# A change to a kernel

A Trainium2 kernel in raw Bass. Each change is traced through the code before it is run; then its result is given, and at the end why.

## The inputs

From the reference program:

~~~python
kernel_name = 'mk_perceiver_d1_seqx_r8_4521a3'
~~~

The reference program's inputs, by name, type and shape:

~~~text
x: float32 [1, 128, 512]
ctx_4096: float32 [1, 2048, 512]
L0_xattn_Wq: float32 [512, 4096]
L0_xattn_Wk: float32 [512, 1024]
L0_xattn_Wv: float32 [512, 1024]
L0_xattn_Wo: float32 [4096, 512]
L0_xattn_q_norm_w: float32 [128]
L0_xattn_k_norm_w: float32 [128]
L0_attn_in_proj_w: float32 [10304, 512]
L0_attn_conv_weight: float32 [6144, 4]
L0_attn_conv_bias: float32 [6144]
L0_attn_dt_bias: float32 [64]
L0_attn_A_log: float32 [64]
L0_attn_D: float32 [64]
L0_attn_norm_weight: float32 [4096]
L0_attn_out_proj_w: float32 [512, 4096]
L0_ffn_weight: float32 [512, 512]
L0_ffn_bias: float32 [512]
L0_ffn_lora_A: float32 [3, 16, 512]
L0_ffn_lora_B: float32 [3, 512, 16]
L0_ffn_lora_start_indices: int32 [4]
~~~

## The kernel

This version passes the check below. Parts that the changes do not touch are left out, as marked.

~~~python
from contextlib import ExitStack
import numpy as np
import concourse.bass as bass
from concourse import mybir
F32 = mybir.dt.float32
F32R = mybir.dt.float32r
I32 = mybir.dt.int32
ALU = mybir.AluOpType
ACT = mybir.ActivationFunctionType
AX = mybir.AxisListType
P = 128
Q = 128
CTX = 2048
KV = CTX + Q
DM = 512
DC = DM // P
HD = 128
HEADS, GROUPS = 32, 8
HPG = HEADS // GROUPS
TILES = KV // P
CHUNK = 512
CHUNKS = CTX // CHUNK
PARTS = CHUNKS + 1
SCORE_BANKS = 7
KT_BATCH = 4
KT_BATCHES = -(-TILES // KT_BATCH)
KN_SLOTS = 2 * KT_BATCH
RMS_EPS = 1e-6
MH, MP, MN, MG = 64, 64, 128, 8
MI = MH * MP
GW = MI // MG
GH = MH // MG
CONV = MI + 2 * MG * MN
TAPS = 4
XBC_TILES = CONV // P
X_TILES = MI // P
BLK = 512
XBC_BLKS, GATE_BLKS = CONV // BLK, MI // BLK
TPB = BLK // P
LN_EPS = 1e-5
ADAPTERS, RANK = 3, 16
AR = ADAPTERS * RANK
def perceiver_program(nc, x, ctx_t, wq, wkv, wo, q_norm, k_norm, w_xbc, w_gate, w_dt, conv_w, conv_b,
                      dt_bias, a_log, d_skip, norm_w, w_out, ffn_w, ffn_b, lora_a, lora_b, starts, picks, out):
    st = ExitStack()
    with st:
        def sem(name):
            return st.enter_context(nc.semaphore(name))
        def sb(name, shape, dt=F32):
            return st.enter_context(nc.sbuf_tensor(name, shape, dt))
# ... lines 51 to 57 left out
        zero1 = sb("zero1", [P, 1])
        qkw = sb("qkw", [P, 4])
        bank = [st.enter_context(nc.psum_tensor(f"bank{n}", [P, 512], F32)) for n in range(8)]
        at = ExitStack()
        def asb(name, shape, dt=F32):
            return at.enter_context(nc.sbuf_tensor(name, shape, dt))
        kv_hi = asb("kv_hi", [P, DC, KV], F32R)
        kv_lo = asb("kv_lo", [P, DC, KV], F32R)
# ... lines 66 to 70 left out
        wkv_raw = asb("wkv_raw", [P, DC, 2 * HD])
        wkv_hi = asb("wkv_hi", [P, DC, 2 * HD], F32R)
        wkv_lo = asb("wkv_lo", [P, DC, 2 * HD], F32R)
        wx_raw = asb("wx_raw", [P, 4, DM])
        wx_hi = asb("wx_hi", [P, 4, DM], F32R)
        wx_lo = asb("wx_lo", [P, 4, DM], F32R)
        qt_hi = asb("qt_hi", [P, HPG * Q], F32R)
        qt_lo = asb("qt_lo", [P, HPG * Q], F32R)
        q_raw = asb("q_raw", [P, HPG, HD])
# ... lines 80 to 82 left out
        o_hi = asb("o_hi", [P, HPG * Q], F32R)
        o_lo = asb("o_lo", [P, HPG * Q], F32R)
# ... lines 85 to 110 left out
        after = sb("after", [P, P])
# ... lines 112 to 139 left out
        small_in = sem("small_in")
        ctx_in = [sem(f"ctx_in{n}") for n in range(CHUNKS)]
        wkv_in = sem("wkv_in")
        wx_in = sem("wx_in")
# ... lines 144 to 150 left out
        xt_hi_ok = sem("xt_hi_ok")
        xt_lo_ok = sem("xt_lo_ok")
        wkv_hi_ok = sem("wkv_hi_ok")
        wkv_ok = sem("wkv_ok")
        wx_hi_ok = sem("wx_hi_ok")
        wx_ok = sem("wx_ok")
        last_scores = sem("last_scores")
        scores = sem("scores")
        part_max_ok = sem("part_max_ok")
# ... lines 160 to 163 left out
        q_done = sem("q_done")
# ... lines 165 to 173 left out
        kv_done = sem("kv_done")
# ... lines 175 to 188 left out
        wo_done = sem("wo_done")
# ... lines 190 to 228 left out
        ffn_done = sem("ffn_done")
        fin_ok = sem("fin_ok")
        out_done = sem("out_done")
        LOOPED = GROUPS - 1
        SMALL2, FFN_LOADS = 7, 6
        N_BLKS = XBC_BLKS + GATE_BLKS
        W_OUT_AT = N_BLKS % 8
        N_SC = HPG * CHUNKS
        N_EX = HPG * PARTS
        PIECE = 512
        block = st.enter_context(nc.Block())
        q_bank, out_bank, key_bank = bank[2], bank[6], bank[7]
        def exp_bank(j):
            return bank[j % 2]
        def kv_bank(j):
            return bank[3 + j % 3]
        def wo_bank(h):
            return bank[5 + h % 2]
        def exps_before(n):
            return n // CHUNKS * PARTS + n % CHUNKS + 1
        def batch_tiles(b):
            return range(KT_BATCH * b, min(KT_BATCH * b + KT_BATCH, TILES))
        @block.sync
        def _(sp):
            sp.dma_start(res[:, :], x).then_inc(x_in, 16)
            sp.dma_start(qkw[:, 0:1], q_norm).then_inc(small_in, 16)
            sp.dma_start(qkw[:, 1:2], k_norm).then_inc(small_in, 16)
            sp.dma_start(wkv_raw[:, :, :], wkv[0]).then_inc(wkv_in, 16)
            for n in range(CHUNKS):
                sp.dma_start(probs[:, :, n * CHUNK:(n + 1) * CHUNK], ctx_t[:, :, n * CHUNK:(n + 1) * CHUNK])\
                    .then_inc(ctx_in[n], 16)
                if n == 0:
                    sp.dma_start(wx_raw[:, :, :], wq[0]).then_inc(wx_in, 16)
            def load_next_projections(i):
                sp.wait_ge(wkv_ok, i + 1)
                sp.dma_start(wkv_raw[:, :, :], wkv[bass.ds(i + 1, 1)].rearrange("g p c n -> p (g c) n")).then_inc(wkv_in, 16)
                sp.wait_ge(wx_ok, i * 2 + 1)
                sp.dma_start(wx_raw[:, :, :], wq[bass.ds(i + 1, 1)].rearrange("g p c n -> p (g c) n")).then_inc(wx_in, 16)
                sp.wait_ge(wx_ok, i * 2 + 2)
                sp.dma_start(wx_raw[:, :, :], wo[bass.ds(i, 1)].rearrange("g p c n -> p (g c) n")).then_inc(wx_in, 16)
            with sp.Fori(0, LOOPED) as i:
                load_next_projections(i)
            sp.wait_ge(wx_ok, 2 * LOOPED + 1)
            sp.dma_start(wx_raw[:, :, :], wo[LOOPED]).then_inc(wx_in, 16)
            sp.wait_ge(kv_done, TILES * GROUPS)
            w_blocks = [w_xbc[n] for n in range(XBC_BLKS)] + [w_gate[n] for n in range(GATE_BLKS)]
            for n in range(8):
                sp.dma_start(w_in[n][:, :, :], w_blocks[n]).then_inc(w_in_in[n], 16)
            sp.wait_ge(res_ok, HPG * GROUPS + 1)
            for dst, src in ((wdt[:, :, :], w_dt), (cw[:, :, :], conv_w), (cb[:, :], conv_b),
                             (dtb[:, :], dt_bias.broadcast_to([P, MH])), (alog[:, :], a_log.broadcast_to([P, MH])),
                             (dskip[:, :], d_skip.broadcast_to([P, MH]))):
                sp.dma_start(dst, src).then_inc(small2_in, 16)
            sp.dma_start(gate[:, :], norm_w.broadcast_to([P, MI])).then_inc(small2_in, 16)
            for dst, src in ((lw[:, :, :], ffn_w), (la[:, :, :], lora_a), (lb[:, :], lora_b),
                             (lbias[:, :], ffn_b.broadcast_to([P, DM])), (lst[:, :], starts.broadcast_to([AR, 4])),
                             (lrow[:, :], picks)):
                sp.dma_start(dst, src).then_inc(ffn_in, 16)
            for n in range(8, len(w_blocks)):
                sp.wait_ge(blk_done, n - 7)
                sp.dma_start(w_in[n % 8][:, :, :], w_blocks[n]).then_inc(w_in_in[n % 8], 16)
            for g in range(MG):
                sp.wait_ge(blk_done, N_BLKS - 8 + g + 1)
                sp.dma_start(w_in[(W_OUT_AT + g) % 8][:, :, :], w_out[g]).then_inc(w_out_in[g], 16)
            sp.wait_ge(fin_ok, 1)
            sp.dma_start(out, fin[:, :]).then_inc(out_done, 16)
            sp.wait_ge(out_done, 16)
        @block.gpsimd
        def _(pool):
            steps = [0]
            def link(ins):
                steps[0] += 1
                ins.then_inc(pool_step, 1)
                pool.wait_ge(pool_step, steps[0])
            nc.gpsimd.memset(neghalf[:, :], -0.5).then_inc(const_ok, 1)
            nc.gpsimd.memset(zero1[:, :], 0.0).then_inc(const_ok, 1)
            nc.gpsimd.memset(rms_eps[:, :], RMS_EPS).then_inc(const_ok, 1)
            nc.gpsimd.memset(inv_hd[:, :], 1.0 / HD).then_inc(const_ok, 1)
            link(nc.gpsimd.memset(ident[:, :], 0.0))
            nc.gpsimd.affine_select(out=ident[:, :], in_=ident[:, :], compare_op=ALU.not_equal, fill=1.0, base=0,
                                    pattern=[[-1, P]], channel_multiplier=1).then_inc(const_ok, 1)
            pool.wait_ge(const_ok, 5)
            def layernorm_root(n):
                pool.wait_ge(ln_var, n)
                nc.gpsimd.tensor_tensor(rstd[:, :], mv[:, 1:2], neghalf[:, 0:1], ALU.pow).then_inc(ln_rs, 1)
            def weights_lo(hi_ready, count, raw, hi, lo, done, cols):
                pool.wait_ge(hi_ready, count)
                r, h, l = (t[:, :, :].rearrange("p c n -> p (c n)") for t in (raw, hi, lo))
                for at_ in range(0, cols, PIECE):
                    s = slice(at_, at_ + PIECE)
                    last = nc.gpsimd.tensor_tensor(l[:, s], r[:, s], h[:, s], ALU.subtract)
                last.then_inc(done, 1)
            def key_root(p, j):
                pool.wait_ge(k_ms_ok, p * TILES + (j + 1))
                nc.gpsimd.tensor_tensor(k_rs[:, j:j + 1], k_ms[:, j:j + 1], rms_eps[:, 0:1], ALU.add).then_inc(k_rs_ok, 1)
                pool.wait_ge(k_rs_ok, p * (2 * TILES) + (2 * j + 1))
                nc.gpsimd.tensor_tensor(k_rs[:, j:j + 1], k_rs[:, j:j + 1], neghalf[:, 0:1], ALU.pow).then_inc(k_rs_ok, 1)
            def query_root(p):
                pool.wait_ge(q_ms_ok, p + 1)
                nc.gpsimd.tensor_tensor(q_rs[:, :], q_ms[:, :], inv_hd[:, :], ALU.mult).then_inc(q_rs_ok, 1)
                pool.wait_ge(q_rs_ok, p * 3 + 1)
                nc.gpsimd.tensor_tensor(q_rs[:, :], q_rs[:, :], rms_eps[:, :], ALU.add).then_inc(q_rs_ok, 1)
                pool.wait_ge(q_rs_ok, p * 3 + 2)
                nc.gpsimd.tensor_tensor(q_rs[:, :], q_rs[:, :], neghalf[:, 0:HPG], ALU.pow).then_inc(q_rs_ok, 1)
            layernorm_root(1)
            weights_lo(wkv_hi_ok, 1, wkv_raw, wkv_hi, wkv_lo, wkv_ok, DC * 2 * HD)
            weights_lo(wx_hi_ok, 1, wx_raw, wx_hi, wx_lo, wx_ok, 4 * DM)
            for j in range(TILES):
                key_root(0, j)
                if j == 8:
                    query_root(0)
            def group(i, more):
                if more:
                    weights_lo(wx_hi_ok, i * 2 + 2, wx_raw, wx_hi, wx_lo, wx_ok, 4 * DM)
                    weights_lo(wkv_hi_ok, i + 2, wkv_raw, wkv_hi, wkv_lo, wkv_ok, DC * 2 * HD)
                    for j in range(TILES):
                        key_root(i + 1, j)
                        if j == 2:
                            query_root(i + 1)
                        if j in (7, 9, 11, 13):
                            k = (j - 7) // 2
                            pool.wait_ge(wx_hi_ok, i * 2 + 3)
                            part = nc.gpsimd.tensor_tensor(wx_lo[:, k, :], wx_raw[:, k, :], wx_hi[:, k, :], ALU.subtract)
                            if k == 3:
                                part.then_inc(wx_ok, 1)
                else:
                    weights_lo(wx_hi_ok, i * 2 + 2, wx_raw, wx_hi, wx_lo, wx_ok, 4 * DM)
            with pool.Fori(0, LOOPED) as i:
                group(i, True)
            group(LOOPED, False)
            pool.wait_ge(res_ok, HPG * GROUPS + 1)
            link(nc.gpsimd.memset(after[:, :], 1.0))
            link(nc.gpsimd.memset(upto[:, :], 1.0))
# ... lines 362 to 390 left out
        def _(act):
            def hi_part(dst, src, done):
                nc.scalar.activation(dst, src, ACT.Copy).then_inc(done, 1)
            def key_squares(p, j):
                act.wait_ge(kv_done, p * TILES + (j + 1))
                if not (isinstance(p, int) and j == 0):
                    act.wait_ge(k_ms_ok, p * TILES + j)
                nc.scalar.activation(junk[:, :], kv_bank(j)[:, 0:HD], ACT.Square, scale=HD ** -0.5,
                                     accum_out=k_ms[:, j:j + 1]).then_inc(k_ms_ok, 1)
            def values_hi(j):
                hi_part(v_hi[:, j, :], kv_bank(j)[:, HD:2 * HD], v_hi_ok)
            def keys_hi(p, b):
                t = batch_tiles(b)
                act.wait_ge(k_tp, p * KT_BATCHES + (b + 1))
                hi_part(kt_hi[:, t.start * P:t.stop * P], key_bank[:, 0:len(t) * P], kt_hi_ok)
            def queries_raw(p):
                act.wait_ge(q_done, p + 1)
                nc.scalar.activation(q_raw[:, :, :].rearrange("p h d -> p (h d)"), q_bank[:, :], ACT.Copy)\
                    .then_inc(q_raw_ok, 1)
            def queries_hi(p):
                act.wait_ge(qt_ok, p + 1)
                hi_part(qt_hi[:, :], q_tmp[:, :, :].rearrange("p h d -> p (h d)"), qt_hi_ok)
            def exps_hi(i, j):
                act.wait_ge(p_tp, i * TILES + (j + 1))
                if j >= 2:
                    act.wait_ge(pv_done, i * TILES + (j - 1))
                hi_part(pt_hi[j % 2][:, :], exp_bank(j)[:, :], pt_hi_ok)
            act.wait_ge(ctx_in[0], 16)
            hi_part(kv_hi[:, :, 0:CHUNK], probs[:, :, 0:CHUNK], ctx_hi_ok)
            act.wait_ge(ln_tp, 1)
            hi_part(kv_hi[:, :, CTX:KV], bank[0][:, :].rearrange("p (c n) -> p c n", c=DC), xt_hi_ok)
            for n in range(1, CHUNKS):
                act.wait_ge(ctx_in[n], 16)
                hi_part(kv_hi[:, :, n * CHUNK:(n + 1) * CHUNK], probs[:, :, n * CHUNK:(n + 1) * CHUNK], ctx_hi_ok)
            for j in range(TILES):
# ... lines 426 to 430 left out
                    keys_hi(0, (j - 6) // KT_BATCH)
                if j == 14:
                    queries_hi(0)
            keys_hi(0, 3)
            keys_hi(0, 4)
            def group(i, more):
                for h in range(HPG):
                    act.wait_ge(max_ok, i * HPG + (h + 1))
                    for c in range(PARTS):
                        if c < CHUNKS:
                            src, dst = bank[(CHUNKS * h + c) % SCORE_BANKS][:, :], probs[:, h, c * CHUNK:(c + 1) * CHUNK]
                        else:
                            src, dst = key_bank[:, h * P:(h + 1) * P], probs[:, h, CTX:KV]
                        nc.scalar.activation(dst, src, ACT.Exp, bias=neg_max[:, h:h + 1],
                                             accum_out=part_sum[:, h, c:c + 1]).then_inc(exp_ok, 1)
                if more:
                    queries_raw(i + 1)
                exps_hi(i, 0)
                if more:
                    key_squares(i + 1, 0)
                for j in range(TILES):
                    if j + 1 < TILES:
                        exps_hi(i, j + 1)
                        if more:
                            key_squares(i + 1, j + 1)
                    act.wait_ge(pv_done, i * TILES + (j + 1))
                    if j + 1 == TILES:
                        hi_part(o_hi[:, :], out_bank[:, :], o_hi_ok)
                    if more:
                        values_hi(j)
                        if j == 7:
                            queries_hi(i + 1)
                        if j in (5, 9, 13):
                            keys_hi(i + 1, (j - 5) // KT_BATCH)
                if more:
                    keys_hi(i + 1, 3)
                    keys_hi(i + 1, 4)
            with act.Fori(0, LOOPED) as i:
                group(i, True)
            group(LOOPED, False)
            act.wait_ge(ln_tp, 2)
            nc.scalar.activation(xnt[:, :, :].rearrange("p c n -> p (c n)"), bank[0][:, :], ACT.Copy).then_inc(xnt_ok, 1)
            act.wait_ge(small2_in, 16 * SMALL2)
# ... lines 474 to 478 left out
            def last_tap(n):
                act.wait_ge(blk_done, n + 1)
                if n >= 2:
                    act.wait_ge(conv_ok, n - 1)
                for t in range(TPB):
                    k = TPB * n + t
                    last = nc.scalar.activation(cacc[n % 2][:, t, :], bank[2 + n % 2][:, t * P:(t + 1) * P], ACT.Identity,
                                                scale=cw[:, k, TAPS - 1:TAPS], bias=cb[:, k:k + 1])
                last.then_inc(tap0_ok, 1)
            def conv_silu(n):
                act.wait_ge(taps_ok, n + 1)
                if n < GATE_BLKS:
                    if n >= 2:
                        act.wait_ge(x_tp, n - 1)
                    dst = xc_t[n % 2][:, :, :]
                else:
                    dst = bc_t[:, TPB * (n - GATE_BLKS):TPB * (n - GATE_BLKS + 1), :]
                nc.scalar.activation(dst, cacc[n % 2][:, :, :], ACT.Silu).then_inc(conv_ok, 1)
            def x_back(n):
                act.wait_ge(x_tp, n + 1)
                nc.scalar.activation(xs[:, n * BLK:(n + 1) * BLK], bank[4 + n % 2][:, :], ACT.Copy).then_inc(xs_ok, 1)
# ... lines 500 to 534 left out
        def _(dve):
            steps = [0]
            def link(ins):
                steps[0] += 1
                ins.then_inc(dve_step, 1)
                dve.wait_ge(dve_step, steps[0])
            def lo_part(dst, src, hi, done):
                nc.vector.tensor_tensor(dst, src, hi, ALU.subtract).then_inc(done, 1)
            def layernorm(n):
                link(nc.vector.bn_stats(stats[:, :], res[:, :]))
                link(nc.vector.bn_aggr(mv[:, :], stats[:, :]))
                nc.vector.tensor_scalar(mv[:, 1:2], mv[:, 1:2], LN_EPS, None, ALU.add).then_inc(ln_var, 1)
                dve.wait_ge(ln_rs, n)
                nc.vector.tensor_scalar(xn[:, :], res[:, :], mv[:, 0:1], rstd[:, 0:1], ALU.subtract, ALU.mult)\
                    .then_inc(ln_out, 1)
            def weights_hi(raw, hi, done):
                nc.vector.tensor_copy(hi[:, :, :], raw[:, :, :]).then_inc(done, 1)
            def keys_normed(p, j):
                dve.wait_ge(k_rs_ok, p * (2 * TILES) + (2 * j + 2))
                if j >= KN_SLOTS:
                    dve.wait_ge(k_tp, p * KT_BATCHES + (j // KT_BATCH - 1))
                nc.vector.tensor_scalar(kn[:, j % KN_SLOTS, :], kv_bank(j)[:, 0:HD], k_rs[:, j:j + 1], None, ALU.mult)\
                    .then_inc(kn_ok, 1)
            def values_lo(p, j):
                dve.wait_ge(v_hi_ok, p * TILES + (j + 1))
                lo_part(v_lo[:, j, :], kv_bank(j)[:, HD:2 * HD], v_hi[:, j, :], v_lo_ok)
            def keys_lo(p, b):
                t = batch_tiles(b)
                s = slice(t.start * P, t.stop * P)
                dve.wait_ge(kt_hi_ok, p * KT_BATCHES + (b + 1))
                lo_part(kt_lo[:, s], key_bank[:, 0:len(t) * P], kt_hi[:, s], kt_lo_ok)
            def queries_squares(p):
                dve.wait_ge(q_raw_ok, p + 1)
                nc.vector.tensor_tensor(q_tmp[:, :, :], q_raw[:, :, :], q_raw[:, :, :], ALU.mult).then_inc(q_sq_ok, 1)
                dve.wait_ge(q_sq_ok, p + 1)
                nc.vector.tensor_reduce(q_ms[:, :], q_tmp[:, :, :], AX.X, ALU.add).then_inc(q_ms_ok, 1)
            def queries_normed(p):
                dve.wait_ge(q_rs_ok, p * 3 + 3)
                nc.vector.tensor_tensor(q_tmp[:, :, :], q_raw[:, :, :], q_rs[:, :].unsqueeze(2).broadcast_to([P, HPG, HD]),
                                        ALU.mult).then_inc(qn_ok, 1)
            def queries_weighted(p):
                dve.wait_ge(q_tp, p + 1)
                nc.vector.tensor_scalar(q_tmp[:, :, :].rearrange("p h d -> p (h d)"), q_bank[:, :], qkw[:, 2:3], None,
                                        ALU.mult).then_inc(qt_ok, 1)
            def queries_lo(p):
                dve.wait_ge(qt_hi_ok, p + 1)
                lo_part(qt_lo[:, :], q_tmp[:, :, :].rearrange("p h d -> p (h d)"), qt_hi[:, :], qt_lo_ok)
            def exps_lo(i, j):
                dve.wait_ge(pt_hi_ok, i * TILES + (j + 1))
                lo_part(pt_lo[j % 2][:, :], exp_bank(j)[:, :], pt_hi[j % 2][:, :], pt_lo_ok)
# ... lines 585 to 587 left out
            layernorm(1)
            dve.wait_ge(small_in, 32)
            link(nc.vector.tensor_scalar(qkw[:, 2:3], qkw[:, 0:1], qkw[:, 1:2], float(HD) ** -0.5, ALU.mult, ALU.mult))
            dve.wait_ge(wkv_in, 16)
            weights_hi(wkv_raw, wkv_hi, wkv_hi_ok)
            dve.wait_ge(xt_hi_ok, 1)
            lo_part(kv_lo[:, :, CTX:KV], bank[0][:, :].rearrange("p (c n) -> p c n", c=DC), kv_hi[:, :, CTX:KV], xt_lo_ok)
            for n in range(CHUNKS):
                s = slice(n * CHUNK, (n + 1) * CHUNK)
                dve.wait_ge(ctx_hi_ok, n + 1)
                lo_part(kv_lo[:, :, s], probs[:, :, s], kv_hi[:, :, s], ctx_lo_ok)
                if n == 0:
                    dve.wait_ge(wx_in, 16)
                    weights_hi(wx_raw, wx_hi, wx_hi_ok)
            for j in range(TILES):
                values_lo(0, j)
                if j == 5:
# ... lines 605 to 618 left out
            def chunk_maximum(i, n):
                dve.wait_ge(scores, i * N_SC + (n + 1))
                nc.vector.tensor_reduce(part_max[:, n // CHUNKS, n % CHUNKS:n % CHUNKS + 1], bank[n % SCORE_BANKS][:, :],
                                        AX.X, ALU.max).then_inc(part_max_ok, 1)
            def latents_maxima(i):
                dve.wait_ge(last_scores, i + 1)
                nc.vector.tensor_reduce(part_max[:, :, CHUNKS], key_bank[:, :].rearrange("p (h n) -> p h n", h=HPG),
                                        AX.X, ALU.max).then_inc(part_max_ok, 1)
            def head_maximum(i, h):
                dve.wait_ge(part_max_ok, i * (N_SC + 1) + (CHUNKS * (h + 1) + 1))
                nc.vector.tensor_reduce(neg_max[:, h:h + 1], part_max[:, h, :], AX.X, ALU.max, negate=True)\
                    .then_inc(max_ok, 1)
            for c in range(CHUNKS):
                chunk_maximum(0, c)
            latents_maxima(0)
            head_maximum(0, 0)
            def group(i, more):
                if more:
                    dve.wait_ge(wx_in, i * 32 + 32)
                    dve.wait_ge(q_done, i + 1)
                    dve.wait_ge(wo_done, i * HPG + 1)
                    weights_hi(wx_raw, wx_hi, wx_hi_ok)
                for h in range(1, HPG):
                    for c in range(CHUNKS):
                        chunk_maximum(i, CHUNKS * h + c)
                    head_maximum(i, h)
                    if h == 1 and more:
                        dve.wait_ge(wkv_in, i * 16 + 32)
                        dve.wait_ge(kv_done, i * TILES + TILES)
                        weights_hi(wkv_raw, wkv_hi, wkv_hi_ok)
                exps_lo(i, 0)
                for j in range(TILES):
                    if j + 1 < TILES:
                        exps_lo(i, j + 1)
                    if j == 2:
                        dve.wait_ge(exp_ok, i * N_EX + N_EX)
                        nc.vector.tensor_reduce(row_sum[:, :], part_sum[:, :, :], AX.X, ALU.add).then_inc(sum_ok, 1)
                        dve.wait_ge(sum_ok, i + 1)
                        nc.vector.reciprocal(inv_sum[:, :], row_sum[:, :]).then_inc(inv_ok, 1)
# ... lines 658 to 660 left out
                    if more:
# ... lines 662 to 668 left out
                            queries_weighted(i + 1)
                        if j == 8:
                            queries_lo(i + 1)
                        if j in (5, 9, 13):
                            keys_lo(i + 1, (j - 5) // KT_BATCH)
                    if j == 7:
                        if more:
                            dve.wait_ge(q_done, i + 2)
                            dve.wait_ge(wx_in, i * 32 + 48)
                        else:
                            dve.wait_ge(wo_done, i * HPG + 1)
                            dve.wait_ge(wx_in, i * 32 + 32)
                        weights_hi(wx_raw, wx_hi, wx_hi_ok)
                if more:
                    keys_lo(i + 1, 3)
                    for c in range(CHUNKS - 1):
                        chunk_maximum(i + 1, c)
                    keys_lo(i + 1, 4)
                    chunk_maximum(i + 1, CHUNKS - 1)
                    latents_maxima(i + 1)
                    head_maximum(i + 1, 0)
                for h in range(HPG):
                    dve.wait_ge(wo_done, i * HPG + (h + 2))
                    dve.wait_ge(res_ok, i * HPG + (h + 1))
                    if h == 0:
                        dve.wait_ge(inv_ok, i + 1)
                    nc.vector.scalar_tensor_tensor(out=res[:, :], in0=wo_bank(h)[:, :], scalar=inv_sum[:, h:h + 1],
                                                   in1=res[:, :], op0=ALU.mult, op1=ALU.add).then_inc(res_ok, 1)
            with dve.Fori(0, LOOPED) as i:
                group(i, True)
            group(LOOPED, False)
            dve.wait_ge(res_ok, HPG * GROUPS + 1)
            layernorm(2)
            dve.wait_ge(small2_in, 16 * SMALL2)
            dve.wait_ge(dt_done, 1)
            X, NA, E, U, L, T = (sp_t[:, k, :] for k in range(6))
            nc.vector.tensor_tensor(X, bank[1][:, 0:MH], dtb[:, :], ALU.add).then_inc(sp_dve, 1)
            dve.wait_ge(sp_dve, 1)
            nc.vector.scalar_tensor_tensor(out=NA, in0=X, scalar=-1.0, in1=X, op0=ALU.mult, op1=ALU.min).then_inc(sp_dve, 1)
# ... lines 708 to 742 left out
            def segments(g):
                if g >= 2:
                    dve.wait_ge(seg_done, 2 * (g - 1))
                nc.vector.tensor_tensor(seg[g % 2][:, :, :], a_dt[:, g * GH:(g + 1) * GH].unsqueeze(2).broadcast_to([P, GH, P]),
                                        after[:, :].unsqueeze(1).broadcast_to([P, GH, P]), ALU.mult).then_inc(seg_ok, 1)
# ... lines 748 to 786 left out
        def _(pe):
            def split_product(dst, a_hi, a_lo, b_hi, b_lo, start, stop):
                nc.tensor.matmul(dst, a_hi, b_hi, start=start, stop=False)
                nc.tensor.matmul(dst, a_hi, b_lo, start=False, stop=False)
                return nc.tensor.matmul(dst, a_lo, b_hi, start=False, stop=stop)
            def rows_transposed(n):
                pe.wait_ge(ln_out, n)
                for c in range(DC):
                    last = nc.tensor.transpose(bank[0][:, c * P:(c + 1) * P], xn[:, c * P:(c + 1) * P], ident[:, :])
                last.then_inc(ln_tp, 1)
            def queries():
                for c in range(DC):
                    last = split_product(q_bank[:, :], kv_hi[:, c, CTX:KV], kv_lo[:, c, CTX:KV], wx_hi[:, c, :], wx_lo[:, c, :],
                                         c == 0, c == DC - 1)
                last.then_inc(q_done, 1)
            def queries_transposed(p):
                pe.wait_ge(qn_ok, p + 1)
                for h in range(HPG):
                    last = nc.tensor.transpose(q_bank[:, h * P:(h + 1) * P], q_tmp[:, h, :], ident[:, :])
                last.then_inc(q_tp, 1)
            def keys_values(p, j):
                if j >= 3:
                    pe.wait_ge(v_lo_ok, p * TILES + (j - 2))
                    pe.wait_ge(kn_ok, p * TILES + (j - 2))
                t = slice(j * P, (j + 1) * P)
                for c in range(DC):
                    last = split_product(kv_bank(j)[:, 0:2 * HD], kv_hi[:, c, t], kv_lo[:, c, t], wkv_hi[:, c, :], wkv_lo[:, c, :],
                                         c == 0, c == DC - 1)
                last.then_inc(kv_done, 1)
            def keys_transposed(p, b):
                t = batch_tiles(b)
                pe.wait_ge(kn_ok, p * TILES + t.stop)
                if b >= 1:
                    pe.wait_ge(kt_lo_ok, p * KT_BATCHES + b)
                for k, j in enumerate(t):
                    last = nc.tensor.transpose(key_bank[:, k * P:(k + 1) * P], kn[:, j % KN_SLOTS, :], ident[:, :])
                last.then_inc(k_tp, 1)
# ... lines 824 to 826 left out
            for j in range(TILES):
                if j == 0:
                    pe.wait_ge(wkv_ok, 1)
                if j < CTX // P and j % (CHUNK // P) == 0:
                    pe.wait_ge(ctx_lo_ok, j // (CHUNK // P) + 1)
                if j == TILES - 1:
                    pe.wait_ge(xt_lo_ok, 1)
                if j == 4:
                    pe.wait_ge(wx_ok, 1)
                    pe.wait_ge(xt_lo_ok, 1)
                    queries()
                if j == 13:
# ... lines 839 to 844 left out
            def chunk_scores(i, n):
                h, c = n // CHUNKS, n % CHUNKS
                s, k = slice(h * P, (h + 1) * P), slice(c * CHUNK, (c + 1) * CHUNK)
                split_product(bank[n % SCORE_BANKS][:, :], qt_hi[:, s], qt_lo[:, s], kt_hi[:, k], kt_lo[:, k], True, True)\
                    .then_inc(scores, 1)
            def latents_scores(p):
                pe.wait_ge(kt_lo_ok, p * KT_BATCHES + KT_BATCHES)
                for h in range(HPG):
                    s = slice(h * P, (h + 1) * P)
                    last = split_product(key_bank[:, s], qt_hi[:, s], qt_lo[:, s], kt_hi[:, CTX:KV], kt_lo[:, CTX:KV], True, True)
                last.then_inc(last_scores, 1)
# ... lines 856 to 861 left out
            def group(i, more):
# ... lines 863 to 882 left out
                        pe.wait_ge(exp_ok, i * N_EX + exps_before(n - SCORE_BANKS))
                    chunk_scores(i, n)
                if more:
                    pe.wait_ge(wx_ok, i * 2 + 2)
                    pe.wait_ge(exp_ok, i * N_EX + exps_before(9))
                    queries()
                    pe.wait_ge(wkv_ok, i + 2)
                    pe.wait_ge(exp_ok, i * N_EX + exps_before(10))
                    keys_values(i + 1, 0)
# ... lines 892 to 895 left out
                for j in range(TILES):
# ... lines 897 to 902 left out
                    pe.wait_ge(pt_lo_ok, i * TILES + (j + 1))
                    split_product(out_bank[:, :], v_hi[:, j, :], v_lo[:, j, :], pt_hi[j % 2][:, :], pt_lo[j % 2][:, :],
                                  j == 0, j == TILES - 1).then_inc(pv_done, 1)
                    if more and j + 2 < TILES:
                        keys_values(i + 1, j + 2)
                if more:
                    keys_transposed(i + 1, 3)
                    pe.wait_ge(qt_lo_ok, i + 2)
                    for c in range(CHUNKS):
                        if c == 3:
                            keys_transposed(i + 1, 4)
                            pe.wait_ge(v_lo_ok, i * TILES + (2 * TILES - 1))
                            pe.wait_ge(kn_ok, i * TILES + (2 * TILES - 1))
                        chunk_scores(i + 1, c)
                    latents_scores(i + 1)
                pe.wait_ge(wx_ok, i * 2 + (3 if more else 2))
                pe.wait_ge(o_lo_ok, i + 1)
                for h in range(HPG):
                    s = slice(h * P, (h + 1) * P)
                    if h >= 2:
                        pe.wait_ge(res_ok, i * HPG + h)
                    split_product(wo_bank(h)[:, :], o_hi[:, s], o_lo[:, s], wx_hi[:, h, :], wx_lo[:, h, :], True, True)\
                        .then_inc(wo_done, 1)
            with pe.Fori(0, LOOPED) as i:
                group(i, True)
            group(LOOPED, False)
            def product(dst, lhs, rhs):
                for c in range(DC):
                    last = nc.tensor.matmul(dst, lhs(c), rhs(c), start=c == 0, stop=c == DC - 1)
                return last
# ... lines 933 to 936 left out
            def x_transposed(n):
                pe.wait_ge(conv_ok, n + 1)
                if n >= 2:
                    pe.wait_ge(xs_ok, n - 1)
                for t in range(TPB):
                    last = nc.tensor.transpose(bank[4 + n % 2][:, t * P:(t + 1) * P], xc_t[n % 2][:, t, :], ident[:, :])
                last.then_inc(x_tp, 1)
# ... lines 944 to 1016 left out
def kernel(**inputs):
    from concourse import bacc
    from concourse.bass_utils import run_bass_kernel_spmd
    def a(name):
        return np.asarray(inputs[name])
    def chunks(m):
        return np.ascontiguousarray(m.reshape(-1, P, m.shape[1]).transpose(1, 0, 2))
    def column_blocks(m, width):
        return np.ascontiguousarray(m.reshape(m.shape[0] // P, P, -1, width).transpose(2, 1, 0, 3))
# ... lines 1026 to 1054 left out
    for name, v in arrays.items():
        given[f"in_{name}"] = np.ascontiguousarray(v)
        args.append(nc.dram_tensor(f"in_{name}", v.shape, mybir.dt.from_np(v.dtype), kind="ExternalInput").ap())
    args.append(nc.dram_tensor("layer_out", (Q, DM), F32, kind="ExternalOutput").ap())
# ... lines 1059 to 1062 left out
~~~

## The check

Each version is built for the chip and then run in the instruction-level simulator with its race detector on. The run must end, and the outputs must be finite and agree with the reference within bounds. A version can fail by a data race, a semaphore race, a deadlock, NaN or inf, wrong values, a read of memory that it has not written, or a refusal by the build. The simulator fills memory that was never written with NaN and refuses most reads of bytes that still belong to an earlier tile. The race detector takes semaphore waits and drains, with what follows from them, as order. Queue order serves between TensorE's matmuls and transposes, except in the row-tile case below; on another engine it does not order a compute instruction's write after an earlier compute instruction's read, whatever the distance. It also counts as data races, when nothing orders them, two engines on one PSUM bank and 32-partition quadrant, reads included; two matmuls from different row tiles of one tiling mode into one bank and quadrant; and two Pool instructions in which different Q7 cores both read or both write the same 16 partitions, the cores being counted from each operand's start partition. A wait on an engine's compute instruction covers its earlier compute instructions. Most reads of SBUF or PSUM bytes last written under another tensor's name are refused, padding included.

## Change 1, to the kernel above

~~~diff
--- before.py
+++ after.py
@@ -72,8 +72,10 @@
         wkv_hi = asb("wkv_hi", [P, DC, 2 * HD], F32R)
         wkv_lo = asb("wkv_lo", [P, DC, 2 * HD], F32R)
         wx_raw = asb("wx_raw", [P, 4, DM])
-        wx_hi = asb("wx_hi", [P, 4, DM], F32R)
-        wx_lo = asb("wx_lo", [P, 4, DM], F32R)
+        wq_hi = asb("wq_hi", [P, 4, DM], F32R)
+        wq_lo = asb("wq_lo", [P, 4, DM], F32R)
+        wo_hi = asb("wo_hi", [P, 4, DM], F32R)
+        wo_lo = asb("wo_lo", [P, 4, DM], F32R)
         qt_hi = asb("qt_hi", [P, HPG * Q], F32R)
         qt_lo = asb("qt_lo", [P, HPG * Q], F32R)
         q_raw = asb("q_raw", [P, HPG, HD])
@@ -152,8 +154,10 @@
         xt_lo_ok = sem("xt_lo_ok")
         wkv_hi_ok = sem("wkv_hi_ok")
         wkv_ok = sem("wkv_ok")
-        wx_hi_ok = sem("wx_hi_ok")
-        wx_ok = sem("wx_ok")
+        wq_hi_ok = sem("wq_hi_ok")
+        wq_ok = sem("wq_ok")
+        wo_hi_ok = sem("wo_hi_ok")
+        wo_ok = sem("wo_ok")
         last_scores = sem("last_scores")
         scores = sem("scores")
         part_max_ok = sem("part_max_ok")
@@ -229,7 +233,7 @@
         ffn_done = sem("ffn_done")
         fin_ok = sem("fin_ok")
         out_done = sem("out_done")
-        LOOPED = GROUPS - 1
+        LOOPED = GROUPS - 2
         SMALL2, FFN_LOADS = 7, 6
         N_BLKS = XBC_BLKS + GATE_BLKS
         W_OUT_AT = N_BLKS % 8
@@ -251,25 +255,34 @@
         @block.sync
         def _(sp):
             sp.dma_start(res[:, :], x).then_inc(x_in, 16)
-            sp.dma_start(qkw[:, 0:1], q_norm).then_inc(small_in, 16)
-            sp.dma_start(qkw[:, 1:2], k_norm).then_inc(small_in, 16)
             sp.dma_start(wkv_raw[:, :, :], wkv[0]).then_inc(wkv_in, 16)
             for n in range(CHUNKS):
                 sp.dma_start(probs[:, :, n * CHUNK:(n + 1) * CHUNK], ctx_t[:, :, n * CHUNK:(n + 1) * CHUNK])\
                     .then_inc(ctx_in[n], 16)
                 if n == 0:
                     sp.dma_start(wx_raw[:, :, :], wq[0]).then_inc(wx_in, 16)
-            def load_next_projections(i):
-                sp.wait_ge(wkv_ok, i + 1)
-                sp.dma_start(wkv_raw[:, :, :], wkv[bass.ds(i + 1, 1)].rearrange("g p c n -> p (g c) n")).then_inc(wkv_in, 16)
-                sp.wait_ge(wx_ok, i * 2 + 1)
-                sp.dma_start(wx_raw[:, :, :], wq[bass.ds(i + 1, 1)].rearrange("g p c n -> p (g c) n")).then_inc(wx_in, 16)
-                sp.wait_ge(wx_ok, i * 2 + 2)
-                sp.dma_start(wx_raw[:, :, :], wo[bass.ds(i, 1)].rearrange("g p c n -> p (g c) n")).then_inc(wx_in, 16)
+                    sp.dma_start(qkw[:, 0:1], q_norm).then_inc(small_in, 16)
+                    sp.dma_start(qkw[:, 1:2], k_norm).then_inc(small_in, 16)
+            sp.wait_ge(wq_ok, 1)
+            sp.dma_start(wx_raw[:, :, :], wq[1]).then_inc(wx_in, 16)
+            def load(dst, src, g, done):
+                src = src[g] if isinstance(g, int) else src[bass.ds(g, 1)].rearrange("g p c n -> p (g c) n")
+                sp.dma_start(dst[:, :, :], src).then_inc(done, 16)
+            def group(i, more, more_q):
+                if more:
+                    sp.wait_ge(wkv_ok, i + 1)
+                    load(wkv_raw, wkv, i + 1, wkv_in)
+                    sp.wait_ge(wq_ok, i + 2)
+                else:
+                    sp.wait_ge(wo_ok, i)
+                load(wx_raw, wo, i, wx_in)
+                if more_q:
+                    sp.wait_ge(wo_ok, i + 1)
+                    load(wx_raw, wq, i + 2, wx_in)
             with sp.Fori(0, LOOPED) as i:
-                load_next_projections(i)
-            sp.wait_ge(wx_ok, 2 * LOOPED + 1)
-            sp.dma_start(wx_raw[:, :, :], wo[LOOPED]).then_inc(wx_in, 16)
+                group(i, True, True)
+            group(LOOPED, True, False)
+            group(LOOPED + 1, False, False)
             sp.wait_ge(kv_done, TILES * GROUPS)
             w_blocks = [w_xbc[n] for n in range(XBC_BLKS)] + [w_gate[n] for n in range(GATE_BLKS)]
             for n in range(8):
@@ -311,13 +324,20 @@
             def layernorm_root(n):
                 pool.wait_ge(ln_var, n)
                 nc.gpsimd.tensor_tensor(rstd[:, :], mv[:, 1:2], neghalf[:, 0:1], ALU.pow).then_inc(ln_rs, 1)
-            def weights_lo(hi_ready, count, raw, hi, lo, done, cols):
-                pool.wait_ge(hi_ready, count)
-                r, h, l = (t[:, :, :].rearrange("p c n -> p (c n)") for t in (raw, hi, lo))
-                for at_ in range(0, cols, PIECE):
-                    s = slice(at_, at_ + PIECE)
-                    last = nc.gpsimd.tensor_tensor(l[:, s], r[:, s], h[:, s], ALU.subtract)
-                last.then_inc(done, 1)
+            def flat(t):
+                return t[:, :, :].rearrange("p c n -> p (c n)")
+            def split_wkv(p):
+                pool.wait_ge(wkv_in, p * 16 + 16)
+                pool.wait_ge(kv_done, p * TILES)
+                r, h, l = flat(wkv_raw), flat(wkv_hi), flat(wkv_lo)
+                nc.gpsimd.tensor_tensor(h, r, zero1[:, 0:1].broadcast_to([P, DC * 2 * HD]), ALU.add).then_inc(wkv_hi_ok, 1)
+                pool.wait_ge(wkv_hi_ok, p + 1)
+                nc.gpsimd.tensor_tensor(l, r, h, ALU.subtract).then_inc(wkv_ok, 1)
+            def lo_quarter(hi_ok, count, k, hi, lo, done):
+                pool.wait_ge(hi_ok, count + (k + 1))
+                part = nc.gpsimd.tensor_tensor(lo[:, k, :], wx_raw[:, k, :], hi[:, k, :], ALU.subtract)
+                if k == 3:
+                    part.then_inc(done, 1)
             def key_root(p, j):
                 pool.wait_ge(k_ms_ok, p * TILES + (j + 1))
                 nc.gpsimd.tensor_tensor(k_rs[:, j:j + 1], k_ms[:, j:j + 1], rms_eps[:, 0:1], ALU.add).then_inc(k_rs_ok, 1)
@@ -331,31 +351,30 @@
                 pool.wait_ge(q_rs_ok, p * 3 + 2)
                 nc.gpsimd.tensor_tensor(q_rs[:, :], q_rs[:, :], neghalf[:, 0:HPG], ALU.pow).then_inc(q_rs_ok, 1)
             layernorm_root(1)
-            weights_lo(wkv_hi_ok, 1, wkv_raw, wkv_hi, wkv_lo, wkv_ok, DC * 2 * HD)
-            weights_lo(wx_hi_ok, 1, wx_raw, wx_hi, wx_lo, wx_ok, 4 * DM)
+            for k in range(4):
+                lo_quarter(wq_hi_ok, 0, k, wq_hi, wq_lo, wq_ok)
             for j in range(TILES):
                 key_root(0, j)
                 if j == 8:
                     query_root(0)
-            def group(i, more):
+                if j >= 13:
+                    lo_quarter(wq_hi_ok, 4, j - 13, wq_hi, wq_lo, wq_ok)
+            def group(i, more, more_q):
                 if more:
-                    weights_lo(wx_hi_ok, i * 2 + 2, wx_raw, wx_hi, wx_lo, wx_ok, 4 * DM)
-                    weights_lo(wkv_hi_ok, i + 2, wkv_raw, wkv_hi, wkv_lo, wkv_ok, DC * 2 * HD)
-                    for j in range(TILES):
+                    split_wkv(i + 1)
+                for j in range(TILES):
+                    if more:
                         key_root(i + 1, j)
                         if j == 2:
                             query_root(i + 1)
-                        if j in (7, 9, 11, 13):
-                            k = (j - 7) // 2
-                            pool.wait_ge(wx_hi_ok, i * 2 + 3)
-                            part = nc.gpsimd.tensor_tensor(wx_lo[:, k, :], wx_raw[:, k, :], wx_hi[:, k, :], ALU.subtract)
-                            if k == 3:
-                                part.then_inc(wx_ok, 1)
-                else:
-                    weights_lo(wx_hi_ok, i * 2 + 2, wx_raw, wx_hi, wx_lo, wx_ok, 4 * DM)
+                    if j in (3, 5, 7, 9):
+                        lo_quarter(wo_hi_ok, i * 4, (j - 3) // 2, wo_hi, wo_lo, wo_ok)
+                    if j in (10, 12, 14, 16) and more_q:
+                        lo_quarter(wq_hi_ok, i * 4 + 8, (j - 10) // 2, wq_hi, wq_lo, wq_ok)
             with pool.Fori(0, LOOPED) as i:
-                group(i, True)
-            group(LOOPED, False)
+                group(i, True, True)
+            group(LOOPED, True, False)
+            group(LOOPED + 1, False, False)
             pool.wait_ge(res_ok, HPG * GROUPS + 1)
             link(nc.gpsimd.memset(after[:, :], 1.0))
             link(nc.gpsimd.memset(upto[:, :], 1.0))
@@ -415,10 +434,15 @@
                 if j >= 2:
                     act.wait_ge(pv_done, i * TILES + (j - 1))
                 hi_part(pt_hi[j % 2][:, :], exp_bank(j)[:, :], pt_hi_ok)
+            def hi_quarter(k, hi, done):
+                hi_part(hi[:, k, :], wx_raw[:, k, :], done)
             act.wait_ge(ctx_in[0], 16)
             hi_part(kv_hi[:, :, 0:CHUNK], probs[:, :, 0:CHUNK], ctx_hi_ok)
             act.wait_ge(ln_tp, 1)
             hi_part(kv_hi[:, :, CTX:KV], bank[0][:, :].rearrange("p (c n) -> p c n", c=DC), xt_hi_ok)
+            act.wait_ge(wx_in, 16)
+            for k in range(4):
+                hi_quarter(k, wq_hi, wq_hi_ok)
             for n in range(1, CHUNKS):
                 act.wait_ge(ctx_in[n], 16)
                 hi_part(kv_hi[:, :, n * CHUNK:(n + 1) * CHUNK], probs[:, :, n * CHUNK:(n + 1) * CHUNK], ctx_hi_ok)
@@ -431,9 +455,13 @@
                     keys_hi(0, (j - 6) // KT_BATCH)
                 if j == 14:
                     queries_hi(0)
+                if 10 <= j < 14:
+                    if j == 10:
+                        act.wait_ge(wx_in, 32)
+                    hi_quarter(j - 10, wq_hi, wq_hi_ok)
             keys_hi(0, 3)
             keys_hi(0, 4)
-            def group(i, more):
+            def group(i, more, more_q):
                 for h in range(HPG):
                     act.wait_ge(max_ok, i * HPG + (h + 1))
                     for c in range(PARTS):
@@ -451,23 +479,35 @@
                 for j in range(TILES):
                     if j + 1 < TILES:
                         exps_hi(i, j + 1)
-                        if more:
+                        if more and j + 2 < TILES:
                             key_squares(i + 1, j + 1)
                     act.wait_ge(pv_done, i * TILES + (j + 1))
                     if j + 1 == TILES:
                         hi_part(o_hi[:, :], out_bank[:, :], o_hi_ok)
                     if more:
                         values_hi(j)
+                        if j + 2 == TILES:
+                            key_squares(i + 1, j + 1)
                         if j == 7:
                             queries_hi(i + 1)
-                        if j in (5, 9, 13):
-                            keys_hi(i + 1, (j - 5) // KT_BATCH)
+                        if j in (5, 9, 13, 15):
+                            keys_hi(i + 1, 3 if j == 15 else (j - 5) // KT_BATCH)
+                    if 1 <= j <= 4:
+                        if j == 1:
+                            act.wait_ge(wx_in, i * 32 + (48 if more else 32))
+                            act.wait_ge(wo_done, i * HPG + 1)
+                        hi_quarter(j - 1, wo_hi, wo_hi_ok)
+                    if more_q and 10 <= j <= 13:
+                        if j == 10:
+                            act.wait_ge(wx_in, i * 32 + 64)
+                            act.wait_ge(q_done, i + 2)
+                        hi_quarter(j - 10, wq_hi, wq_hi_ok)
                 if more:
-                    keys_hi(i + 1, 3)
                     keys_hi(i + 1, 4)
             with act.Fori(0, LOOPED) as i:
-                group(i, True)
-            group(LOOPED, False)
+                group(i, True, True)
+            group(LOOPED, True, False)
+            group(LOOPED + 1, False, False)
             act.wait_ge(ln_tp, 2)
             nc.scalar.activation(xnt[:, :, :].rearrange("p c n -> p (c n)"), bank[0][:, :], ACT.Copy).then_inc(xnt_ok, 1)
             act.wait_ge(small2_in, 16 * SMALL2)
@@ -547,8 +587,6 @@
                 dve.wait_ge(ln_rs, n)
                 nc.vector.tensor_scalar(xn[:, :], res[:, :], mv[:, 0:1], rstd[:, 0:1], ALU.subtract, ALU.mult)\
                     .then_inc(ln_out, 1)
-            def weights_hi(raw, hi, done):
-                nc.vector.tensor_copy(hi[:, :, :], raw[:, :, :]).then_inc(done, 1)
             def keys_normed(p, j):
                 dve.wait_ge(k_rs_ok, p * (2 * TILES) + (2 * j + 2))
                 if j >= KN_SLOTS:
@@ -589,16 +627,17 @@
             dve.wait_ge(small_in, 32)
             link(nc.vector.tensor_scalar(qkw[:, 2:3], qkw[:, 0:1], qkw[:, 1:2], float(HD) ** -0.5, ALU.mult, ALU.mult))
             dve.wait_ge(wkv_in, 16)
-            weights_hi(wkv_raw, wkv_hi, wkv_hi_ok)
-            dve.wait_ge(xt_hi_ok, 1)
-            lo_part(kv_lo[:, :, CTX:KV], bank[0][:, :].rearrange("p (c n) -> p c n", c=DC), kv_hi[:, :, CTX:KV], xt_lo_ok)
+            nc.vector.tensor_copy(wkv_hi[:, :, :], wkv_raw[:, :, :]).then_inc(wkv_hi_ok, 1)
+            dve.wait_ge(wkv_hi_ok, 1)
+            lo_part(wkv_lo[:, :, :], wkv_raw[:, :, :], wkv_hi[:, :, :], wkv_ok)
             for n in range(CHUNKS):
                 s = slice(n * CHUNK, (n + 1) * CHUNK)
                 dve.wait_ge(ctx_hi_ok, n + 1)
                 lo_part(kv_lo[:, :, s], probs[:, :, s], kv_hi[:, :, s], ctx_lo_ok)
                 if n == 0:
-                    dve.wait_ge(wx_in, 16)
-                    weights_hi(wx_raw, wx_hi, wx_hi_ok)
+                    dve.wait_ge(xt_hi_ok, 1)
+                    lo_part(kv_lo[:, :, CTX:KV], bank[0][:, :].rearrange("p (c n) -> p c n", c=DC), kv_hi[:, :, CTX:KV],
+                            xt_lo_ok)
             for j in range(TILES):
                 values_lo(0, j)
                 if j == 5:
@@ -633,19 +672,10 @@
             latents_maxima(0)
             head_maximum(0, 0)
             def group(i, more):
-                if more:
-                    dve.wait_ge(wx_in, i * 32 + 32)
-                    dve.wait_ge(q_done, i + 1)
-                    dve.wait_ge(wo_done, i * HPG + 1)
-                    weights_hi(wx_raw, wx_hi, wx_hi_ok)
                 for h in range(1, HPG):
                     for c in range(CHUNKS):
                         chunk_maximum(i, CHUNKS * h + c)
                     head_maximum(i, h)
-                    if h == 1 and more:
-                        dve.wait_ge(wkv_in, i * 16 + 32)
-                        dve.wait_ge(kv_done, i * TILES + TILES)
-                        weights_hi(wkv_raw, wkv_hi, wkv_hi_ok)
                 exps_lo(i, 0)
                 for j in range(TILES):
                     if j + 1 < TILES:
@@ -669,22 +699,13 @@
                             queries_weighted(i + 1)
                         if j == 8:
                             queries_lo(i + 1)
-                        if j in (5, 9, 13):
-                            keys_lo(i + 1, (j - 5) // KT_BATCH)
-                    if j == 7:
-                        if more:
-                            dve.wait_ge(q_done, i + 2)
-                            dve.wait_ge(wx_in, i * 32 + 48)
-                        else:
-                            dve.wait_ge(wo_done, i * HPG + 1)
-                            dve.wait_ge(wx_in, i * 32 + 32)
-                        weights_hi(wx_raw, wx_hi, wx_hi_ok)
+                        if j in (5, 9, 13, 15):
+                            keys_lo(i + 1, 3 if j == 15 else (j - 5) // KT_BATCH)
                 if more:
-                    keys_lo(i + 1, 3)
-                    for c in range(CHUNKS - 1):
+                    chunk_maximum(i + 1, 0)
+                    keys_lo(i + 1, 4)
+                    for c in range(1, CHUNKS):
                         chunk_maximum(i + 1, c)
-                    keys_lo(i + 1, 4)
-                    chunk_maximum(i + 1, CHUNKS - 1)
                     latents_maxima(i + 1)
                     head_maximum(i + 1, 0)
                 for h in range(HPG):
@@ -696,7 +717,8 @@
                                                    in1=res[:, :], op0=ALU.mult, op1=ALU.add).then_inc(res_ok, 1)
             with dve.Fori(0, LOOPED) as i:
                 group(i, True)
-            group(LOOPED, False)
+            group(LOOPED, True)
+            group(LOOPED + 1, False)
             dve.wait_ge(res_ok, HPG * GROUPS + 1)
             layernorm(2)
             dve.wait_ge(small2_in, 16 * SMALL2)
@@ -796,7 +818,7 @@
                 last.then_inc(ln_tp, 1)
             def queries():
                 for c in range(DC):
-                    last = split_product(q_bank[:, :], kv_hi[:, c, CTX:KV], kv_lo[:, c, CTX:KV], wx_hi[:, c, :], wx_lo[:, c, :],
+                    last = split_product(q_bank[:, :], kv_hi[:, c, CTX:KV], kv_lo[:, c, CTX:KV], wq_hi[:, c, :], wq_lo[:, c, :],
                                          c == 0, c == DC - 1)
                 last.then_inc(q_done, 1)
             def queries_transposed(p):
@@ -832,7 +854,7 @@
                 if j == TILES - 1:
                     pe.wait_ge(xt_lo_ok, 1)
                 if j == 4:
-                    pe.wait_ge(wx_ok, 1)
+                    pe.wait_ge(wq_ok, 1)
                     pe.wait_ge(xt_lo_ok, 1)
                     queries()
                 if j == 13:
@@ -883,7 +905,7 @@
                         pe.wait_ge(exp_ok, i * N_EX + exps_before(n - SCORE_BANKS))
                     chunk_scores(i, n)
                 if more:
-                    pe.wait_ge(wx_ok, i * 2 + 2)
+                    pe.wait_ge(wq_ok, i + 2)
                     pe.wait_ge(exp_ok, i * N_EX + exps_before(9))
                     queries()
                     pe.wait_ge(wkv_ok, i + 2)
@@ -903,10 +925,12 @@
                     pe.wait_ge(pt_lo_ok, i * TILES + (j + 1))
                     split_product(out_bank[:, :], v_hi[:, j, :], v_lo[:, j, :], pt_hi[j % 2][:, :], pt_lo[j % 2][:, :],
                                   j == 0, j == TILES - 1).then_inc(pv_done, 1)
-                    if more and j + 2 < TILES:
+                    if more and j + 2 < TILES - 1:
                         keys_values(i + 1, j + 2)
+                    if more and j + 2 == TILES:
+                        keys_values(i + 1, j + 1)
+                        keys_transposed(i + 1, 3)
                 if more:
-                    keys_transposed(i + 1, 3)
                     pe.wait_ge(qt_lo_ok, i + 2)
                     for c in range(CHUNKS):
                         if c == 3:
@@ -915,17 +939,18 @@
                             pe.wait_ge(kn_ok, i * TILES + (2 * TILES - 1))
                         chunk_scores(i + 1, c)
                     latents_scores(i + 1)
-                pe.wait_ge(wx_ok, i * 2 + (3 if more else 2))
+                pe.wait_ge(wo_ok, i + 1)
                 pe.wait_ge(o_lo_ok, i + 1)
                 for h in range(HPG):
                     s = slice(h * P, (h + 1) * P)
                     if h >= 2:
                         pe.wait_ge(res_ok, i * HPG + h)
-                    split_product(wo_bank(h)[:, :], o_hi[:, s], o_lo[:, s], wx_hi[:, h, :], wx_lo[:, h, :], True, True)\
+                    split_product(wo_bank(h)[:, :], o_hi[:, s], o_lo[:, s], wo_hi[:, h, :], wo_lo[:, h, :], True, True)\
                         .then_inc(wo_done, 1)
             with pe.Fori(0, LOOPED) as i:
                 group(i, True)
-            group(LOOPED, False)
+            group(LOOPED, True)
+            group(LOOPED + 1, False)
             def product(dst, lhs, rhs):
                 for c in range(DC):
                     last = nc.tensor.matmul(dst, lhs(c), rhs(c), start=c == 0, stop=c == DC - 1)
~~~

### Trace

1. The diff, in order.
- Buffers: `wx_hi`/`wx_lo` become `wq_hi`, `wq_lo`, `wo_hi`, `wo_lo`, each `[P, 4, DM]`.
- Semaphores: `wx_hi_ok`/`wx_ok` become four. `LOOPED` goes 7 to 6, so groups 6 and 7 are unrolled.
- SP: the small loads move later; `wq[1]` is preloaded; then per group `wkv[i+1]`, `wo[i]`, `wq[i+2]`.
- Pool: `split_wkv` makes both wkv parts; `lo_quarter` makes the wq/wo low parts.
- ACT: `hi_quarter` makes the wq/wo high parts; `key_squares(16)` and `keys_hi(3)` move.
- DVE: `weights_hi` goes; the first `wkv_lo` moves here from Pool and the `kv_lo` latents are reordered; `keys_lo(3)`/`keys_lo(4)` move.
- PE: new operands and waits; tile 16 and `keys_transposed(3)` move to j=15.

2. Do `wx_in` counts match? Loads: wq0 16, wq1 32, then for i=0..5 wo[i] 32i+48 and wq[i+2] 32i+64. For i=6, wo[6] gives 240; `i * 32 + 48` is 240. For i=7, wo[7] gives 256; `i * 32 + 32` is 256. Each load waits for the preceding contents' low part (`wq_ok` i+2, `wo_ok` i+1, or `wo_ok` 7 at i=7). Pool got there after the ACT high parts, so only one load is in flight and no read of `wx_raw` is overtaken. The counts agree.

3. Quarter counts: `wq_hi_ok` reaches 4 and 8 in the preamble, then i*4+12 in group i. Pool waits `i*4+8+(k+1)`. `wo_hi_ok` starts at 0 and Pool waits `i*4+(k+1)`. `wq_ok` ends at 8: two in the preamble and six in the loop. PE asks i+2, at most 8 at i=6. `wo_ok` ends at 8. These close.

4. May ACT overwrite `wq_hi` while `queries()` reads it? In the loop `act.wait_ge(q_done, i + 2)` covers group i+1's queries. In the preamble at j=10 only `wx_in` 32 is printed. `key_squares(0, 10)` would need `kv_done` 11, and PE issues queries before tile 4; the Trainium skill states matmuls complete in program order. The ACT tile-loop lines are partly left out, though `values_hi` reading tile 10 requires a comparable kv wait. For `wo_hi`, `act.wait_ge(wo_done, i * HPG + 1)` covers the previous group's output products, on the same offset that DVE used. Pool's low writes follow these high increments.

5. `split_wkv(p)`: `wkv_in` p*16+16 is the load of `wkv[p]`; `kv_done` p*TILES covers all PE reads of the previous high and low parts. For p=1 it waits 17, for p=7 119. The high write is awaited by `wkv_hi_ok` p+1 before the subtract: DVE contributed 1, Pool p. `zero1` is memset before `const_ok` 5, and Pool may take SBUF operands with a zero-step broadcast. The widths are 1024 on both sides. No order is missing.

6. DVE preamble: `wkv_lo` waits `wkv_hi_ok` 1. Chunk 0's low part, then `xt_hi_ok`, then latents. PE still waits `xt_lo_ok` before queries. Moving `small_in` after one chunk only delays DVE, because its loads need no consumer. Removed DVE waits: `q_tmp` reuse is held by `q_raw_ok` (ACT after `q_done`), `v_lo` by `v_hi_ok` (ACT after `pv_done`), `kn` by `k_rs_ok`, which goes back through `kv_done` to PE past its transposes. Nothing is uncovered.

7. Could the unrolled group 6 lose a wait? `if not (isinstance(p, int) and j == 0)` now skips `k_ms_ok` for p=7, j=0, which had happened only for p=0. `junk` and `k_ms[:, 0:1]` are rewritten. However `kv_done` 120 follows PE's `keys_transposed(6, 4)`, which waited `kn_ok` 119. That came from DVE `keys_normed(6, 16)` after `k_rs_ok`, made by Pool after `k_ms_ok` 119. The chain supplies the order.

8. Tile 16 at PE j=15: `keys_values` waits `v_lo_ok` and `kn_ok` p*17+14, so bank 4's tile 13 readers are finished. `keys_transposed(3)` waits `kn_ok` p*17+16 and `kt_lo_ok` 3; tile 15 was issued at j=13. ACT at j=15 passes `pv_done` 16, then needs `kv_done` 17, which PE issues after that product. `keys_hi(3)` follows, then DVE `keys_lo(3)`; DVE's `exps_lo(16)` came earlier. Where `keys_normed` sits on DVE is left out, but PE's product at j=15 needs from DVE only `exps_lo(15)`. No cycle appears.

9. Scores of the next group: c=0..2 need key batches 0..2, covered by `kt_lo_ok` 3; c=3 comes after `keys_transposed(4)`, which waits `kt_lo_ok` 4. DVE's `chunk_maximum(i+1, 0)` before `keys_lo(4)` needs only c=0. Pool's j=9 low quarter precedes ACT's j=10 wait for `wq[i+2]` and depends on ACT work before j=10. No deadlock there.

10. Space: growth is 4*8192 - 2*8192 = 16384 bytes per partition. Names live together in the group loop, shapes taken from their indexing at 4 bytes per element:
- `kv_hi`, `kv_lo`, `probs`: 3*34816 = 104448.
- `kt_hi`, `kt_lo`, `v_hi`, `v_lo`: 4*8704 = 34816, running 139264.
- wkv raw/hi/lo: 12288, running 151552.
- `wx_raw` and four parts: 40960, running 192512.
- `qt_hi`, `qt_lo`, `q_raw`, `q_tmp`: 8192, running 200704.
- `kn`: 4096, running 204800.
- `pt_hi`, `pt_lo`, two each: 8192, running 212992.
- `o_hi`, `o_lo`: 4096, running 217088.
- `res`: 2048, running 219136, before `xn`, `ident`, `junk` and the small ones.

11. What is the limit? The Trainium skill's SBUF page gives 224 KiB active less 16 KiB of DMA-descriptor scratch, about 208 KiB or 212992 bytes. The sum exceeds that by at least 6144. Before the change the same sum is 202752, plus some KiB of small tensors, which fits. Can any of these share bytes? All are read under their own names in the group loop, so likely no. Could the scratch be smaller? The builder setup in `kernel` is partly left out; no printed DMA is issued from Pool, so a reduced carveout is possible but not shown. At 224 KiB the total would fit.

12. Weighing: synchronization closes. The riskiest skipped wait, `key_squares(7, 0)`, is closed by `pe.wait_ge(kn_ok, p * TILES + t.stop)`. The added 16 KiB carries the live attention tensors past the ordinary 208 KiB. The forecast is a refusal for space at build, uncertain only through the unprinted scratch setting.

Verdict before the run: the build refuses it (chance of passing: 42 in 100).

### Result

The version passed the check.

## Why change 1 passed

A near version was refused by the build:

~~~text
AssertionError: tensor_tensor on nc.gpsimd: max with in0 dt.float32, in1 dt.float32 and out dt.float32r has no Pool-engine datapath: with a floating-point out the Pool engine runs only pow, or add, subtract and mult on floating-point inputs (neuron-cc: NCC_IBIR766 "the Pool engine only supports pow/add/subtract/mult for float TensorTensor", or NCC_IXCG966 / NCC_IXCG083 when in0 is a 32- or 64-bit integer); use nc.vector.tensor_tensor
  line 309, in perceiver_program: @block.gpsimd
  line 375, in _: group(i, True, True)
  line 364, in group: split_wkv(i + 1)
  line 333, in split_wkv: nc.gpsimd.tensor_tensor(h, r, r, ALU.max).then_inc(wkv_hi_ok, 1)
~~~

From that version to this one:

~~~diff
--- before.py
+++ after.py
@@ -331,5 +331,5 @@
                 pool.wait_ge(kv_done, p * TILES)
                 r, h, l = flat(wkv_raw), flat(wkv_hi), flat(wkv_lo)
-                nc.gpsimd.tensor_tensor(h, r, r, ALU.max).then_inc(wkv_hi_ok, 1)
+                nc.gpsimd.tensor_tensor(h, r, zero1[:, 0:1].broadcast_to([P, DC * 2 * HD]), ALU.add).then_inc(wkv_hi_ok, 1)
                 pool.wait_ge(wkv_hi_ok, p + 1)
                 nc.gpsimd.tensor_tensor(l, r, h, ALU.subtract).then_inc(wkv_ok, 1)
~~~

The easiest place to break is Pool's new first step in `split_wkv`, where a `tensor_tensor` writes the F32R tile `wkv_hi` from the F32 `wkv_raw`. The passing line is `nc.gpsimd.tensor_tensor(h, r, zero1[:, 0:1].broadcast_to([P, DC * 2 * HD]), ALU.add)`.

The near version had `h, r, r, ALU.max` there. The build refused it in the loop call `group(i, True, True)`, so nothing ran. The rule comes from the message: with a floating-point out, Pool runs only pow, or add, subtract and mult on floating-point inputs. Adding `zero1` satisfies it and still gives the high part; the following `ALU.subtract` was already legal.

Its data is ordered. `zero1` is written before `pool.wait_ge(const_ok, 5)`. `pool.wait_ge(wkv_in, p * 16 + 16)` covers the load, `pool.wait_ge(kv_done, p * TILES)` covers TensorE's reads of the old parts, and `pool.wait_ge(wkv_hi_ok, p + 1)` stands between the two Pool instructions, which the race detector takes as order; all their operands start at partition 0, so each Q7 core reads of `wkv_hi` only what it wrote itself.

That the version passed also shows the builder placed all its tensors; the printed code does not show the exact limit. The simulator pass settles nothing about a chip.

The trace in hindsight. Steps 10 to 12 produced the wrong forecast. Step 11 took "about 208 KiB or 212992 bytes" as what the builder enforces, though it also noted that the setup in `kernel` is unprinted and that 224 KiB would hold the total. The arithmetic recounts: the named tensors come to 219136 bytes if none share, which leaves 10240 of 229376. The assumption was that the 16 KiB of SWDGE descriptor scratch is charged here. The printed code issues every DMA shown from `sp`, so a reduced carveout was possible, and with the setup unprinted that figure was no sure basis for a refusal. Which limit the builder used is not shown; that it fits is shown by the pass alone.

Step 5 closed the `split_wkv` write on "Pool may take SBUF operands", naming neither the operation nor the F32R output. That was the place the near version broke. The kernel already ran Pool `ALU.subtract`, into F32R, and `ALU.add`, which was evidence in favour of the new line.

To carry over. When a change moves an elementwise step onto Pool, check the ALU operation against the input and output dtypes before its waits. A space total that exceeds the limit only if the full 16 KiB of DMA-descriptor scratch is charged does not settle a refusal where no printed DMA is issued from Pool and the builder setup, which may reduce the carveout, is unprinted.
